# A change to a kernel

A Trainium2 kernel in raw Bass. Each change is traced through the code before it is run; then its result is given, and at the end why.

## The inputs

The reference program's inputs, by name, type and shape:

~~~text
r_dense_features: float32 [2048, 128]
ids: int32 [2048, 26]
tbl_0: float32 [1000, 128]
tbl_1: float32 [1250, 128]
tbl_2: float32 [1250, 128]
tbl_3: float32 [1250, 128]
tbl_4: float32 [1000, 128]
tbl_5: float32 [1250, 128]
tbl_6: float32 [12500, 128]
tbl_7: float32 [125000, 128]
tbl_8: float32 [1000, 128]
tbl_9: float32 [12500, 128]
tbl_10: float32 [1000, 128]
tbl_11: float32 [1250, 128]
tbl_12: float32 [1000, 128]
tbl_13: float32 [1250, 128]
tbl_14: float32 [1250, 128]
tbl_15: float32 [1250, 128]
tbl_16: float32 [1000, 128]
tbl_17: float32 [1000, 128]
tbl_18: float32 [12500, 128]
tbl_19: float32 [12500, 128]
tbl_20: float32 [1250, 128]
tbl_21: float32 [1000, 128]
tbl_22: float32 [1000, 128]
tbl_23: float32 [12500, 128]
tbl_24: float32 [1000, 128]
tbl_25: float32 [12500, 128]
W_top1: float32 [607, 512]
b_top1: float32 [512]
W_top2: float32 [512, 256]
b_top2: float32 [256]
W_top3: float32 [256, 1]
~~~

## The kernel

This version passes the check below.

~~~python
from contextlib import ExitStack
import numpy as np
import concourse.bass as bass
from concourse import mybir
P = 128
BATCH = 2048
D = 128
FIELDS = 26
FEATURES = FIELDS + 1
TILE = 256
TILES = BATCH // TILE
SUBS = TILE // P
H1, H2 = 512, 256
ONE_HOT = [0, 4, 8, 10, 12, 16, 17]
GATHERED = [f for f in range(FIELDS) if f not in ONE_HOT]
OH = len(ONE_HOT)
OH_ROWS = 1000
CHUNKS = 8
OH_P = OH_ROWS // CHUNKS
HALF = CHUNKS // 2
GATHERS = len(GATHERED)
WEIGHT_LOADS = 9
GROUP = 4
GROUPS = -(-GATHERS // GROUP)
FIRST_GROUP = GATHERS - (GROUPS - 1) * GROUP
TURN_SLOTS = 4
AHEAD = 2
BANK = 512
FPAD = 32
QUAD = 4
COLS = FEATURES - 1
QUADS = P // QUAD
PER = 8
GRAMS = QUADS // PER
ORDER = [0] + [1 + f for f in ONE_HOT] + [1 + f for f in GATHERED]
PAIRS = FEATURES * COLS // 2
STRIPS = [(i, 4, i + 4, FEATURES - i - 4) for i in range(0, FEATURES - 4, 4)]
CORNERS = [(i, min(3, FEATURES - 1 - i), i + 1, min(3, FEATURES - 1 - i)) for i in range(0, FEATURES - 1, 4)]
RECTS = [[STRIPS[0], STRIPS[4], CORNERS[6]], [STRIPS[1], STRIPS[3]], [STRIPS[2], STRIPS[5]] + CORNERS[:6]]
PAIR_CHUNKS = len(RECTS)
CHUNK_ROWS = [sum(n * m for _, n, _, m in rects) for rects in RECTS]
assert max(CHUNK_ROWS) <= P
def pair_start(i):
    return i * COLS - i * (i - 1) // 2
def lay_out_w1(w):
    chunks = []
    for rects in RECTS:
        chunk, at = np.zeros((P, w.shape[1]), w.dtype), 0
        for i0, n, j0, m in rects:
            for i in range(i0, i0 + n):
                for j in range(j0, j0 + m):
                    if i < j:
                        a, b = sorted((ORDER[i], ORDER[j]))
                        chunk[at] = w[D + pair_start(a) + b - a - 1]
                    at += 1
        chunks.append(chunk)
    return np.stack(chunks + [w[:D], w[D + PAIRS:]])
MOVES = sum(len(rects) for rects in RECTS)
F32 = mybir.dt.float32
F32R = mybir.dt.float32r
F16 = mybir.dt.float16
I32 = mybir.dt.int32
ALU = mybir.AluOpType
ACT = mybir.ActivationFunctionType
L1_BLOCKS = H1 // P
L2_BLOCKS = H2 // P
MLP_USES = L1_BLOCKS + L2_BLOCKS + 1
def build(nc, x_t, ids_gather, ids_one_hot, tables, w1, b1, w2, b2, w3, out):
    with ExitStack() as ctx:
        def sb(name, shape, dt=F32):
            return ctx.enter_context(nc.sbuf_tensor(name, shape, dt))
        def psum(name, shape):
            return ctx.enter_context(nc.psum_tensor(name, shape, F32))
        def sem(name):
            return ctx.enter_context(nc.semaphore(name))
        ident = sb("ident", [P, P])
        select = sb("select", [P, OH, P], F16)
        row_i = sb("row_i", [P, CHUNKS], I32)
        row_f = sb("row_f", [P, CHUNKS])
        table_parts = sb("table_parts", [P, 2, OH, CHUNKS, D], F32R)
        idx = [sb(f"idx{s}", [P, GATHERS], I32) for s in range(SUBS)]
        oh_ids_h = sb("oh_ids_h", [P, BATCH], F16)
        one_hot = sb("one_hot", [P, 2, CHUNKS, TILE], F32R)
        x_sb = sb("x_sb", [P, BATCH])
        rows = sb("rows", [P, SUBS, GATHERS, D])
        ET = sb("ET", [P, SUBS, QUADS, QUAD, FPAD])
        gram = sb("gram", [P, COLS, TILE])
        z = sb("z", [P, PAIR_CHUNKS, TILE])
        w1_sb = sb("w1_sb", [P, PAIR_CHUNKS + 1, H1])
        w2_sb = sb("w2_sb", [P, L1_BLOCKS, H2])
        w3_sb = sb("w3_sb", [P, L2_BLOCKS])
        b1_sb = sb("b1_sb", [P, L1_BLOCKS])
        b2_sb = sb("b2_sb", [P, L2_BLOCKS])
        h1 = sb("h1", [P, L1_BLOCKS, TILE])
        h2 = sb("h2", [P, L2_BLOCKS, TILE])
        y = sb("y", [1, BATCH])
        table_f32 = ET[:, :, :, :, :].rearrange("p s q r f -> p (s q r f)")[:, 0:OH * CHUNKS * D]
        oh_ids = gram[0:OH, 0:BATCH // TILE, :].rearrange("t j b -> t (j b)").bitcast(I32)
        w1_again = h1[:, 0:H1 // TILE, :].rearrange("p j b -> p (j b)")
        table_f32 = table_f32.rearrange("p (t c d) -> p t c d", t=OH, c=CHUNKS)
        ps_blocks = psum("ps_blocks", [P, TURN_SLOTS * GROUP, P])
        ps_turn = ps_blocks[:, :, :].rearrange("p (slot k) b -> p slot k b", k=GROUP)
        ps_gram = ps_blocks[:, :, :].rearrange("p (slot q) c -> p slot q c", q=PER)
        ps_ids = psum("ps_ids", [P, 2, BANK])
        ps_acc = psum("ps_acc", [P, 2, BANK])
        idx_in = [sem(f"idx_in{s}") for s in range(SUBS)]
        oh_ids_in = sem("oh_ids_in")
        x_in = sem("x_in")
        rows_in = [[sem(f"rows_in{s}_{g}") for g in range(GROUPS)] for s in range(SUBS)]
        w_in = sem("w_in")
        table_in = [sem(f"table_in{t}") for t in range(OH)]
        zeroed = sem("zeroed")
        consts = sem("consts")
        row_f_done = sem("row_f_done")
        ids_zero = sem("ids_zero")
        ids_cast = sem("ids_cast")
        part_hi = sem("part_hi")
        part_lo = sem("part_lo")
        pad_zero = sem("pad_zero")
        w1_summed = sem("w1_summed")
        ids_spread = sem("ids_spread")
        one_hot_done = sem("one_hot_done")
        half_done = sem("half_done")
        look_out = sem("look_out")
        turned = [sem(f"turned{s}") for s in range(SUBS)]
        turn_out = sem("turn_out")
        x_out = sem("x_out")
        gram_done = sem("gram_done")
        gram_out_dve = sem("gram_out_dve")
        gram_out_act = sem("gram_out_act")
        z_in = sem("z_in")
        z_last_in = sem("z_last_in")
        acc_done = sem("acc_done")
        acc_out = sem("acc_out")
        z_read = sem("z_read")
        y_out = sem("y_out")
        def static(i, *tiles):
            return isinstance(i, int) and i in tiles
        def group(g):
            return (FIRST_GROUP, 0) if g == 0 else (GROUP, FIRST_GROUP + (g - 1) * GROUP)
        def gram_block(s, g, r):
            at = s * P + r * QUADS + g * PER
            return (gram[0:COLS, :, at:at + PER],
                    ps_gram[r * FPAD:r * FPAD + COLS, g % 2, :, r * COLS:(r + 1) * COLS].rearrange("i q j -> i j q"))
        def moves(first, count):
            pairs = []
            for c, rects in enumerate(RECTS):
                p = 0
                for i0, n, j0, m in rects:
                    pairs.append((z[p:p + n * m, c, first:first + count],
                                  gram[i0:i0 + n, j0 - 1:j0 - 1 + m, first:first + count]))
                    p += n * m
            return pairs
        def columns(j):
            if not isinstance(j, int) or j < TILES - 1:
                return j * TILE, 0, TILE
            s = j - (TILES - 1)
            return (TILES - 1) * TILE + s * P, s * P, P
        def acc_slot(n):
            return (n + OH) % 2
        def by_sample(features):
            return features.rearrange("d s q r -> d s r q")
        def in_samples(source):
            return source.rearrange("d (s r q) -> d s r q", s=SUBS, r=QUAD)
        block = ctx.enter_context(nc.Block())
        @block.sync
        def _(sp):
            def load_idx(first, s):
                sp.dma_start(idx[s][:, :], ids_gather[bass.ds(first, P), :]).then_inc(idx_in[s], 16)
            def next_idx(i, s):
                first = sp.snap((i + 1) * TILE + s * P)
                sp.wait_ge(turned[s], GROUPS * (i + 1))
                load_idx(first, s)
            def move_pairs(i):
                copies = sp.snap(2 * SUBS * GRAMS * (i + 1))
                sp.wait_ge(gram_out_act, copies)
                sp.wait_ge(gram_out_dve, copies)
                if not static(i, 0):
                    sp.wait_ge(z_read, i)
                for to, source in moves(0, TILE):
                    sp.dma_start(to, source).then_inc(z_in, 16)
            def move_last_pairs():
                sp.wait_ge(z_read, TILES - 1)
                for s in range(SUBS):
                    copies = 2 * GRAMS * (SUBS * (TILES - 1) + s + 1)
                    sp.wait_ge(gram_out_act, copies)
                    sp.wait_ge(gram_out_dve, copies)
                    if s == 0:
                        for to, source in moves(0, P):
                            sp.dma_start(to, source).then_inc(z_in, 16)
                    else:
                        for to, source in moves(P, P)[0::2]:
                            sp.dma_start(to, source).then_inc(z_last_in, 16)
            for s in range(SUBS):
                load_idx(s * P, s)
            sp.dma_start(oh_ids[:, :], ids_one_hot).then_inc(oh_ids_in, 16)
            for t in range(OH):
                sp.dma_start(table_f32[0:OH_P, t, :, :], tables[ONE_HOT[t]].rearrange(
                    "(p c) d -> p c d", c=CHUNKS)).then_inc(table_in[t], 16)
            sp.dma_start(x_sb[:, :], x_t).then_inc(x_in, 16)
            for c in range(PAIR_CHUNKS + 1):
                sp.dma_start(w1_sb[:, c, :], w1[c, :, :]).then_inc(w_in, 16)
            sp.dma_start(w1_again, w1[PAIR_CHUNKS + 1, :, :]).then_inc(w_in, 16)
            sp.dma_start(w2_sb[:, :, :], w2.rearrange("(c p) n -> p c n", p=P)).then_inc(w_in, 16)
            sp.dma_start(w3_sb[:, :], w3).then_inc(w_in, 16)
            sp.dma_start(b1_sb[:, :], b1).then_inc(w_in, 16)
            sp.dma_start(b2_sb[:, :], b2).then_inc(w_in, 16)
            def tile(i):
                for s in range(SUBS):
                    next_idx(i, s)
                move_pairs(i)
            tile(0)
            with sp.Fori(1, TILES - 1) as i:
                tile(i)
            move_last_pairs()
        @block.gpsimd
        def _(pool):
            pool.memset(ident[:, :], 0.0).then_inc(zeroed, 1)
            pool.memset(select[:, :, :], 0.0).then_inc(zeroed, 1)
            pool.iota(row_i[:, :], pattern=[[1, CHUNKS]], base=0, channel_multiplier=CHUNKS).then_inc(consts, 1)
            pool.wait_ge(zeroed, 2)
            pool.affine_select(out=ident[:, :], in_=ident[:, :], compare_op=ALU.not_equal, fill=1.0, base=0,
                               pattern=[[-1, P]], channel_multiplier=1).then_inc(consts, 1)
            pool.affine_select(out=select[:, :, :], in_=select[:, :, :], compare_op=ALU.not_equal, fill=1.0,
                               base=0, pattern=[[-1, OH], [0, P]], channel_multiplier=1).then_inc(consts, 1)
            def gather(s):
                for n, f in enumerate(GATHERED):
                    pool.indirect_dma_start(
                        out=rows[:, s, n, :], out_offset=None, in_=tables[f],
                        in_offset=bass.IndirectOffsetOnAxis(ap=idx[s][:, n:n + 1], axis=0),
                    ).then_inc(rows_in[s][(n + GROUP - FIRST_GROUP) // GROUP], 16)
            for s in range(SUBS):
                pool.wait_ge(idx_in[s], 16)
                gather(s)
            landed = [pool.alloc_register(f"landed{s}") for s in range(SUBS)]
            for s in range(SUBS):
                pool.reg_mov(landed[s], 32)
            with pool.Fori(1, TILES) as i:
                for s in range(SUBS):
                    count = pool.snap(landed[s])
                    pool.wait_ge(turned[s], GROUPS * i)
                    pool.wait_ge(idx_in[s], count)
                    pool.reg_add(landed[s], landed[s], 16)
                    gather(s)
        @block.vector
        def _(dve):
            dve.memset(oh_ids_h[:, :], 0.0).then_inc(ids_zero, 1)
            dve.wait_ge(consts, 3)
            dve.tensor_copy(row_f[:, :], row_i[:, :]).then_inc(row_f_done, 1)
            dve.wait_ge(oh_ids_in, 16)
            dve.wait_ge(ids_zero, 1)
            dve.tensor_copy(oh_ids_h[0:OH, :], oh_ids[:, :]).then_inc(ids_cast, 1)
            dve.wait_ge(row_f_done, 1)
            def low_part(t):
                dve.wait_ge(part_hi, t + 1)
                dve.tensor_tensor(table_parts[0:OH_P, 1, t, :, :], table_f32[0:OH_P, t, :, :],
                                  table_parts[0:OH_P, 0, t, :, :], ALU.subtract).then_inc(part_lo, 1)
            def one_hots(i, ts):
                for t in ts:
                    dve.wait_ge(ids_spread, OH * i + t + 1)
                    for h in range(2):
                        if t >= 2:
                            dve.wait_ge(half_done, 2 * (OH * i + t - 2) + h + 1)
                        elif not static(i, 0) and t == 0 and h == 0:
                            dve.wait_ge(half_done, 2 * OH * i)
                        dve.tensor_tensor(
                            one_hot[0:OH_P, t % 2, h * HALF:(h + 1) * HALF, :],
                            ps_ids[0:OH_P, t % 2, 0:TILE].unsqueeze(1).to_broadcast([OH_P, HALF, TILE]),
                            row_f[0:OH_P, h * HALF:(h + 1) * HALF].unsqueeze(2).to_broadcast([OH_P, HALF, TILE]),
                            ALU.is_equal).then_inc(one_hot_done, 1)
            def gram_out(i, s):
                if s == 0 and not static(i, 0):
                    dve.wait_ge(z_in, 16 * MOVES * i)
                for g in range(GRAMS):
                    dve.wait_ge(gram_done, GRAMS * (SUBS * i + s) + g + 1)
                    for r in (0, 1):
                        dve.tensor_copy(*gram_block(s, g, r)).then_inc(gram_out_dve, 1)
            def tile(i, more=True):
                one_hots(i, range(AHEAD, OH))
                if static(i, 0):
                    dve.memset(ET[:, :, :, :, FEATURES:FPAD], 0.0).then_inc(pad_zero, 1)
                gram_out(i, 0)
                if more:
                    one_hots(i + 1, range(AHEAD))
                gram_out(i, 1)
                if static(i, 0):
                    dve.wait_ge(w_in, 16 * WEIGHT_LOADS)
                    dve.tensor_tensor(w1_sb[:, PAIR_CHUNKS, :], w1_sb[:, PAIR_CHUNKS, :], w1_again,
                                      ALU.add).then_inc(w1_summed, 1)
            for t in range(OH):
                if t < AHEAD:
                    one_hots(0, [t])
                low_part(t)
            dve.wait_ge(part_lo, OH)
            tile(0)
            with dve.Fori(1, TILES - 1) as i:
                tile(i)
            tile(TILES - 1, more=False)
        @block.scalar
        def _(act):
            for t in range(OH):
                act.wait_ge(table_in[t], 16)
                act.activation(table_parts[0:OH_P, 0, t, :, :], table_f32[0:OH_P, t, :, :], ACT.Copy).then_inc(part_hi, 1)
            act.wait_ge(x_in, 16)
            act.wait_ge(part_lo, OH)
            def dense_out(i):
                if not static(i, 0):
                    act.wait_ge(gram_done, SUBS * GRAMS * i)
                act.activation(by_sample(ET[:, :, :, :, 0]), in_samples(x_sb[:, bass.ds(i * TILE, TILE)]),
                               ACT.Copy).then_inc(x_out, 1)
            def looked_up_out(i, t):
                act.wait_ge(half_done, 2 * (OH * i + t + 1))
                act.activation(by_sample(ET[:, :, :, :, 1 + t]), in_samples(ps_acc[:, t % 2, 0:TILE]),
                               ACT.Copy).then_inc(look_out, 1)
            def turned_out(i, s, g):
                act.wait_ge(turned[s], GROUPS * i + g + 1)
                k, f = group(g)
                f += 1 + OH
                act.activation(ET[:, s, :, :, f:f + k].rearrange("d q r f -> d f r q"),
                               ps_turn[:, g % TURN_SLOTS, 0:k, :].rearrange("d f (r q) -> d f r q", q=QUADS),
                               ACT.Copy).then_inc(turn_out, 1)
            def gram_out(i, s, g):
                if s == 0 and g == 0 and not static(i, 0):
                    act.wait_ge(z_in, 16 * MOVES * i)
                act.wait_ge(gram_done, GRAMS * (SUBS * i + s) + g + 1)
                for r in (2, 3):
                    act.activation(*gram_block(s, g, r), ACT.Copy).then_inc(gram_out_act, 1)
            def relu(j, n, out, bias):
                act.wait_ge(acc_done, MLP_USES * j + n + 1)
                act.activation(out, ps_acc[:, acc_slot(n), 0:columns(j)[2]], ACT.Relu, bias=bias).then_inc(acc_out, 1)
            def layer_1_out(j, ms):
                for m in ms:
                    relu(j, m, h1[:, m, 0:columns(j)[2]], b1_sb[:, m:m + 1])
            def layer_2_out(j):
                for m in range(L2_BLOCKS):
                    relu(j, L1_BLOCKS + m, h2[:, m, 0:columns(j)[2]], b2_sb[:, m:m + 1])
            def layer_3_out(j):
                first, _, count = columns(j)
                act.wait_ge(acc_done, MLP_USES * (j + 1))
                act.activation(y[:, bass.ds(first, count)], ps_acc[0:1, acc_slot(MLP_USES - 1), 0:count],
                               ACT.Copy).then_inc(acc_out, 1)
            def tile(i, last=False):
                dense_out(i)
                for t in range(OH):
                    looked_up_out(i, t)
                    if 0 <= t - 1 < GROUPS:
                        turned_out(i, 0, t - 1)
                if static(i, 1):
                    act.wait_ge(w1_summed, 1)
                if not static(i, 0):
                    layer_1_out(i - 1, [0])
                for g in range(GRAMS):
                    gram_out(i, 0, g)
                if not static(i, 0):
                    layer_1_out(i - 1, range(1, L1_BLOCKS))
                for g in range(GROUPS):
                    turned_out(i, 1, g)
                if not static(i, 0) and not last:
                    layer_2_out(i - 1)
                for g in range(GRAMS):
                    if g == GRAMS - 1 and not static(i, 0) and not last:
                        layer_3_out(i - 1)
                    gram_out(i, 1, g)
            tile(0)
            act.wait_ge(w_in, 16 * WEIGHT_LOADS)
            with act.Fori(1, TILES - 1) as i:
                tile(i)
            tile(TILES - 1, last=True)
            act.wait_ge(gram_out_act, 2 * SUBS * GRAMS * TILES)
            act.wait_ge(gram_out_dve, 2 * SUBS * GRAMS * TILES)
            for to, source in moves(P, P)[1::2]:
                act.dma_start(to, source).then_inc(z_last_in, 16)
            layer_2_out(TILES - 2)
            layer_3_out(TILES - 2)
            for j in (TILES - 1, TILES):
                layer_1_out(j, range(L1_BLOCKS))
                layer_2_out(j)
                layer_3_out(j)
            act.wait_ge(acc_out, MLP_USES * (TILES + 1))
            act.dma_start(out.rearrange("b o -> o b"), y[:, :]).then_inc(y_out, 16)
            act.wait_ge(y_out, 16)
        @block.tensor
        def _(pe):
            def spread_ids(i, t):
                pe.matmul(ps_ids[0:OH_P, t % 2, 0:TILE], select[:, t, 0:OH_P], oh_ids_h[:, bass.ds(i * TILE, TILE)],
                          start=True, stop=True).then_inc(ids_spread, 1)
            def spread_ahead(i):
                if not static(i, 0):
                    pe.wait_ge(one_hot_done, 2 * OH * i)
                for t in range(2):
                    spread_ids(i, t)
            def look_up(i, t):
                if t >= 2:
                    pe.wait_ge(look_out, OH * i + t - 1)
                elif t == 0 and static(i, 1):
                    pe.wait_ge(look_out, OH)
                elif t == 0 and not static(i, 0):
                    pe.wait_ge(acc_out, MLP_USES * (i - 1))
                if static(i, 0):
                    pe.wait_ge(part_lo, t + 1)
                for h in range(2):
                    pe.wait_ge(one_hot_done, 2 * (OH * i + t) + h + 1)
                    for c in range(HALF):
                        for part in range(2):
                            last = pe.matmul(ps_acc[:, t % 2, 0:TILE], table_parts[0:OH_P, part, t, h * HALF + c, :],
                                             one_hot[0:OH_P, t % 2, h * HALF + c, :], start=(h + c + part == 0),
                                             stop=(h == 1 and c == HALF - 1 and part == 1))
                    last.then_inc(half_done, 1)
                if t + 2 < OH:
                    spread_ids(i, t + 2)
            def turn(i, s, g):
                if g >= TURN_SLOTS:
                    pe.wait_ge(turn_out, GROUPS * (SUBS * i + s) + g + 1 - TURN_SLOTS)
                elif g == 0 and not (static(i, 0) and s == 0):
                    pe.wait_ge(gram_out_dve, 2 * GRAMS * (SUBS * i + s))
                    pe.wait_ge(gram_out_act, 2 * GRAMS * (SUBS * i + s))
                count, f = group(g)
                pe.wait_ge(rows_in[s][g], 16 * count * (i + 1))
                for k in range(count):
                    last = pe.transpose(ps_turn[:, g % TURN_SLOTS, k, :], rows[:, s, f + k, :], ident[:, :])
                last.then_inc(turned[s], 1)
            def grams(i, s, g):
                if s == 0 and g == 0:
                    pe.wait_ge(x_out, i + 1)
                    pe.wait_ge(look_out, OH * (i + 1))
                if g == 0:
                    pe.wait_ge(turn_out, GROUPS * (SUBS * i + s + 1))
                elif g >= 2:
                    pe.wait_ge(gram_out_dve, 2 * (GRAMS * (SUBS * i + s) + g - 1))
                    pe.wait_ge(gram_out_act, 2 * (GRAMS * (SUBS * i + s) + g - 1))
                for q in range(PER):
                    quad = ET[:, s, g * PER + q, :, :]
                    last = pe.matmul(ps_gram[:, g % 2, q, 0:QUAD * COLS], quad, quad[:, :, 1:FEATURES],
                                     start=True, stop=True)
                last.then_inc(gram_done, 1)
            def layer_1(j, ms):
                first, at, count = columns(j)
                lone = isinstance(j, int) and j >= TILES - 1
                for m in ms:
                    if m >= 2:
                        pe.wait_ge(acc_out, MLP_USES * j + m - 1)
                    elif lone:
                        pe.wait_ge(acc_out, MLP_USES * j)
                    else:
                        pe.wait_ge(look_out, OH * (j + 2) - 1 + m)
                    w = slice(m * P, (m + 1) * P)
                    pe.matmul(ps_acc[:, acc_slot(m), 0:count], w1_sb[:, PAIR_CHUNKS, w], x_sb[:, bass.ds(first, count)],
                              start=True, stop=False)
                    if m == 0 and lone and j == TILES:
                        pe.wait_ge(z_last_in, 16 * MOVES)
                    elif m == 0:
                        pe.wait_ge(z_in, 16 * MOVES * (j + 1))
                    for c, k in enumerate(CHUNK_ROWS):
                        last = pe.matmul(ps_acc[:, acc_slot(m), 0:count], w1_sb[0:k, c, w], z[0:k, c, at:at + count],
                                         start=False, stop=(c == PAIR_CHUNKS - 1))
                    last.then_inc(acc_done, 1)
            def layer_2(j):
                count = columns(j)[2]
                for m in range(L2_BLOCKS):
                    pe.wait_ge(acc_out, MLP_USES * j + L1_BLOCKS)
                    for c in range(L1_BLOCKS):
                        last = pe.matmul(ps_acc[:, acc_slot(L1_BLOCKS + m), 0:count], w2_sb[:, c, m * P:(m + 1) * P],
                                         h1[:, c, 0:count], start=(c == 0), stop=(c == L1_BLOCKS - 1))
                        if m == 0 and c == 0:
                            last.then_inc(z_read, 1)
                    last.then_inc(acc_done, 1)
            def layer_3(j):
                count = columns(j)[2]
                pe.wait_ge(acc_out, MLP_USES * (j + 1) - 1)
                for c in range(L2_BLOCKS):
                    last = pe.matmul(ps_acc[0:1, acc_slot(MLP_USES - 1), 0:count], w3_sb[:, c:c + 1], h2[:, c, 0:count],
                                     start=(c == 0), stop=(c == L2_BLOCKS - 1))
                last.then_inc(acc_done, 1)
            def tile(i, last=False):
                for t in range(OH):
                    look_up(i, t)
                    if 0 <= t - 1 < GROUPS:
                        turn(i, 0, t - 1)
                if not last:
                    spread_ahead(i + 1)
                if static(i, 0):
                    pe.wait_ge(pad_zero, 1)
                else:
                    layer_1(i - 1, [0])
                for g in range(GRAMS):
                    grams(i, 0, g)
                if not static(i, 0):
                    layer_1(i - 1, range(1, L1_BLOCKS))
                for g in range(GROUPS):
                    turn(i, 1, g)
                if not static(i, 0) and not last:
                    layer_2(i - 1)
                for g in range(GRAMS):
                    if g == GRAMS - 1 and not static(i, 0) and not last:
                        layer_3(i - 1)
                    grams(i, 1, g)
            pe.wait_ge(consts, 3)
            pe.wait_ge(ids_cast, 1)
            spread_ahead(0)
            tile(0)
            pe.wait_ge(x_in, 16)
            pe.wait_ge(w_in, 16 * WEIGHT_LOADS)
            pe.wait_ge(w1_summed, 1)
            with pe.Fori(1, TILES - 1) as i:
                tile(i)
            tile(TILES - 1, last=True)
            layer_2(TILES - 2)
            layer_3(TILES - 2)
            for j in (TILES - 1, TILES):
                layer_1(j, range(L1_BLOCKS))
                layer_2(j)
                layer_3(j)
def kernel(**inputs):
    import concourse.bacc as bacc
    from concourse.bass_utils import run_bass_kernel_spmd
    nc = bacc.Bacc("TRN2", target_bir_lowering=False, num_devices=1)
    arrays = {}
    def given(name, array):
        arrays[name] = np.ascontiguousarray(array)
        return nc.dram_tensor(name, arrays[name].shape, mybir.dt.from_np(arrays[name].dtype), kind="ExternalInput").ap()
    ids = np.asarray(inputs["ids"])
    x_t = given("x_t", np.asarray(inputs["r_dense_features"]).T)
    ids_gather = given("ids_gather", ids[:, GATHERED])
    ids_one_hot = given("ids_one_hot", ids[:, ONE_HOT].T)
    tables = [given(f"tbl_{f}", np.asarray(inputs[f"tbl_{f}"])) for f in range(FIELDS)]
    w1 = given("w1", lay_out_w1(np.asarray(inputs["W_top1"])))
    b1 = given("b1", np.asarray(inputs["b_top1"]).reshape(L1_BLOCKS, P).T)
    w2 = given("w2", np.asarray(inputs["W_top2"]))
    b2 = given("b2", np.asarray(inputs["b_top2"]).reshape(L2_BLOCKS, P).T)
    w3 = given("w3", np.asarray(inputs["W_top3"]).reshape(L2_BLOCKS, P).T)
    out = nc.dram_tensor("out", (BATCH, 1), F32, kind="ExternalOutput").ap()
    build(nc, x_t, ids_gather, ids_one_hot, tables, w1, b1, w2, b2, w3, out)
    r = run_bass_kernel_spmd(nc, [arrays], core_ids=[0])
    return r.results[0]["out"]
~~~

## The check

Each version is built for the chip and then run in the instruction-level simulator with its race detector on. The run must end, and the outputs must be finite and agree with the reference within bounds. A version can fail by a data race, a semaphore race, a deadlock, NaN or inf, wrong values, a read of memory that it has not written, or a refusal by the build. The simulator fills memory that was never written with NaN and refuses most reads of bytes that still belong to an earlier tile. The race detector takes semaphore waits and drains, with what follows from them, as order. Queue order serves between TensorE's matmuls and transposes, except in the row-tile case below; on another engine it does not order a compute instruction's write after an earlier compute instruction's read, whatever the distance. It also counts as data races, when nothing orders them, two engines on one PSUM bank and 32-partition quadrant, reads included; two matmuls from different row tiles of one tiling mode into one bank and quadrant; and two Pool instructions in which different Q7 cores both read or both write the same 16 partitions, the cores being counted from each operand's start partition. A wait on an engine's compute instruction covers its earlier compute instructions. Most reads of SBUF or PSUM bytes last written under another tensor's name are refused, padding included.

## Change 1, to the kernel above

~~~diff
--- before.py
+++ after.py
@@ -19,7 +19,7 @@
 OH_P = OH_ROWS // CHUNKS
 HALF = CHUNKS // 2
 GATHERS = len(GATHERED)
-WEIGHT_LOADS = 9
+WEIGHT_LOADS = 7
 GROUP = 4
 GROUPS = -(-GATHERS // GROUP)
 FIRST_GROUP = GATHERS - (GROUPS - 1) * GROUP
@@ -39,7 +39,8 @@
 RECTS = [[STRIPS[0], STRIPS[4], CORNERS[6]], [STRIPS[1], STRIPS[3]], [STRIPS[2], STRIPS[5]] + CORNERS[:6]]
 PAIR_CHUNKS = len(RECTS)
 CHUNK_ROWS = [sum(n * m for _, n, _, m in rects) for rects in RECTS]
-assert max(CHUNK_ROWS) <= P
+Z_ROWS = max(CHUNK_ROWS)
+assert Z_ROWS <= P and Z_ROWS == CHUNK_ROWS[-1]
 def pair_start(i):
     return i * COLS - i * (i - 1) // 2
 def lay_out_w1(w):
@@ -56,6 +57,7 @@
         chunks.append(chunk)
     return np.stack(chunks + [w[:D], w[D + PAIRS:]])
 MOVES = sum(len(rects) for rects in RECTS)
+LAST_BY_POOL = 4
 F32 = mybir.dt.float32
 F32R = mybir.dt.float32r
 F16 = mybir.dt.float16
@@ -64,6 +66,7 @@
 ACT = mybir.ActivationFunctionType
 L1_BLOCKS = H1 // P
 L2_BLOCKS = H2 // P
+PART_PRODUCTS = [(0, 0), (1, 0), (0, 1)]
 MLP_USES = L1_BLOCKS + L2_BLOCKS + 1
 def build(nc, x_t, ids_gather, ids_one_hot, tables, w1, b1, w2, b2, w3, out):
     with ExitStack() as ctx:
@@ -86,17 +89,21 @@
         ET = sb("ET", [P, SUBS, QUADS, QUAD, FPAD])
         gram = sb("gram", [P, COLS, TILE])
         z = sb("z", [P, PAIR_CHUNKS, TILE])
-        w1_sb = sb("w1_sb", [P, PAIR_CHUNKS + 1, H1])
-        w2_sb = sb("w2_sb", [P, L1_BLOCKS, H2])
+        z_parts = sb("z_parts", [P, 2, PAIR_CHUNKS, TILE], F32R)
+        w1_dense = sb("w1_dense", [P, H1])
+        w1_parts = sb("w1_parts", [P, 2, PAIR_CHUNKS, H1], F32R)
+        w2_parts = sb("w2_parts", [P, 2, L1_BLOCKS, H2], F32R)
         w3_sb = sb("w3_sb", [P, L2_BLOCKS])
         b1_sb = sb("b1_sb", [P, L1_BLOCKS])
         b2_sb = sb("b2_sb", [P, L2_BLOCKS])
         h1 = sb("h1", [P, L1_BLOCKS, TILE])
-        h2 = sb("h2", [P, L2_BLOCKS, TILE])
-        y = sb("y", [1, BATCH])
+        h1_parts = sb("h1_parts", [P, 2, L1_BLOCKS, TILE], F32R)
+        h2 = h1[:, 0:L2_BLOCKS, :]
+        y = x_sb[0:1, :]
         table_f32 = ET[:, :, :, :, :].rearrange("p s q r f -> p (s q r f)")[:, 0:OH * CHUNKS * D]
         oh_ids = gram[0:OH, 0:BATCH // TILE, :].rearrange("t j b -> t (j b)").bitcast(I32)
-        w1_again = h1[:, 0:H1 // TILE, :].rearrange("p j b -> p (j b)")
+        gram_room = gram[:, BATCH // TILE:BATCH // TILE + 3 * H1 // TILE, :].rearrange("p (n j) b -> p n (j b)", n=3)
+        w1_again = gram_room[:, 2, :]
         table_f32 = table_f32.rearrange("p (t c d) -> p t c d", t=OH, c=CHUNKS)
         ps_blocks = psum("ps_blocks", [P, TURN_SLOTS * GROUP, P])
         ps_turn = ps_blocks[:, :, :].rearrange("p (slot k) b -> p slot k b", k=GROUP)
@@ -107,6 +114,7 @@
         oh_ids_in = sem("oh_ids_in")
         x_in = sem("x_in")
         rows_in = [[sem(f"rows_in{s}_{g}") for g in range(GROUPS)] for s in range(SUBS)]
+        w_dense_in = sem("w_dense_in")
         w_in = sem("w_in")
         table_in = [sem(f"table_in{t}") for t in range(OH)]
         zeroed = sem("zeroed")
@@ -130,9 +138,14 @@
         gram_out_act = sem("gram_out_act")
         z_in = sem("z_in")
         z_last_in = sem("z_last_in")
+        z_pool_in = sem("z_pool_in")
+        z_hi = sem("z_hi")
+        z_lo = sem("z_lo")
+        w_hi = sem("w_hi")
+        w_lo = sem("w_lo")
+        h1_lo = sem("h1_lo")
         acc_done = sem("acc_done")
         acc_out = sem("acc_out")
-        z_read = sem("z_read")
         y_out = sem("y_out")
         def static(i, *tiles):
             return isinstance(i, int) and i in tiles
@@ -151,11 +164,11 @@
                                   gram[i0:i0 + n, j0 - 1:j0 - 1 + m, first:first + count]))
                     p += n * m
             return pairs
-        def columns(j):
-            if not isinstance(j, int) or j < TILES - 1:
-                return j * TILE, 0, TILE
-            s = j - (TILES - 1)
-            return (TILES - 1) * TILE + s * P, s * P, P
+        w1_rooms = [z[:, 0:H1 // TILE, :].rearrange("p c b -> p (c b)"), gram_room[:, 0, :], gram_room[:, 1, :]]
+        weight_pieces = [(w1_rooms[c], w1_parts[:, :, c, :]) for c in (1, 2, 0)]
+        weight_pieces.append((h1[:, :, :].rearrange("p c b -> p (c b)"),
+                              w2_parts[:, :, :, :].rearrange("p part c n -> p part (c n)")))
+        IN_GRAM = 2
         def acc_slot(n):
             return (n + OH) % 2
         def by_sample(features):
@@ -172,15 +185,17 @@
                 sp.wait_ge(turned[s], GROUPS * (i + 1))
                 load_idx(first, s)
             def move_pairs(i):
+                if static(i, 0):
+                    sp.wait_ge(w_lo, IN_GRAM + 1)
                 copies = sp.snap(2 * SUBS * GRAMS * (i + 1))
                 sp.wait_ge(gram_out_act, copies)
                 sp.wait_ge(gram_out_dve, copies)
                 if not static(i, 0):
-                    sp.wait_ge(z_read, i)
+                    sp.wait_ge(z_lo, i)
                 for to, source in moves(0, TILE):
                     sp.dma_start(to, source).then_inc(z_in, 16)
             def move_last_pairs():
-                sp.wait_ge(z_read, TILES - 1)
+                sp.wait_ge(z_lo, TILES - 1)
                 for s in range(SUBS):
                     copies = 2 * GRAMS * (SUBS * (TILES - 1) + s + 1)
                     sp.wait_ge(gram_out_act, copies)
@@ -189,7 +204,7 @@
                         for to, source in moves(0, P):
                             sp.dma_start(to, source).then_inc(z_in, 16)
                     else:
-                        for to, source in moves(P, P)[0::2]:
+                        for to, source in moves(P, P)[LAST_BY_POOL:]:
                             sp.dma_start(to, source).then_inc(z_last_in, 16)
             for s in range(SUBS):
                 load_idx(s * P, s)
@@ -198,10 +213,11 @@
                 sp.dma_start(table_f32[0:OH_P, t, :, :], tables[ONE_HOT[t]].rearrange(
                     "(p c) d -> p c d", c=CHUNKS)).then_inc(table_in[t], 16)
             sp.dma_start(x_sb[:, :], x_t).then_inc(x_in, 16)
-            for c in range(PAIR_CHUNKS + 1):
-                sp.dma_start(w1_sb[:, c, :], w1[c, :, :]).then_inc(w_in, 16)
-            sp.dma_start(w1_again, w1[PAIR_CHUNKS + 1, :, :]).then_inc(w_in, 16)
-            sp.dma_start(w2_sb[:, :, :], w2.rearrange("(c p) n -> p c n", p=P)).then_inc(w_in, 16)
+            sp.dma_start(w1_dense[:, :], w1[PAIR_CHUNKS, :, :]).then_inc(w_dense_in, 16)
+            sp.dma_start(w1_again, w1[PAIR_CHUNKS + 1, :, :]).then_inc(w_dense_in, 16)
+            for c in (1, 2, 0):
+                sp.dma_start(w1_rooms[c], w1[c, :, :]).then_inc(w_in, 16)
+            sp.dma_start(h1[:, :, :], w2.rearrange("(c p) n -> p c n", p=P)).then_inc(w_in, 16)
             sp.dma_start(w3_sb[:, :], w3).then_inc(w_in, 16)
             sp.dma_start(b1_sb[:, :], b1).then_inc(w_in, 16)
             sp.dma_start(b2_sb[:, :], b2).then_inc(w_in, 16)
@@ -242,6 +258,11 @@
                     pool.wait_ge(idx_in[s], count)
                     pool.reg_add(landed[s], landed[s], 16)
                     gather(s)
+            pool.wait_ge(z_lo, TILES - 1)
+            pool.wait_ge(gram_out_act, 2 * SUBS * GRAMS * TILES)
+            pool.wait_ge(gram_out_dve, 2 * SUBS * GRAMS * TILES)
+            for to, source in moves(P, P)[:LAST_BY_POOL]:
+                pool.dma_start(to, source).then_inc(z_pool_in, 16)
         @block.vector
         def _(dve):
             dve.memset(oh_ids_h[:, :], 0.0).then_inc(ids_zero, 1)
@@ -249,7 +270,8 @@
             dve.tensor_copy(row_f[:, :], row_i[:, :]).then_inc(row_f_done, 1)
             dve.wait_ge(oh_ids_in, 16)
             dve.wait_ge(ids_zero, 1)
-            dve.tensor_copy(oh_ids_h[0:OH, :], oh_ids[:, :]).then_inc(ids_cast, 1)
+            for part in (slice(0, TILE), slice(TILE, BATCH)):
+                dve.tensor_copy(oh_ids_h[0:OH, part], oh_ids[:, part]).then_inc(ids_cast, 1)
             dve.wait_ge(row_f_done, 1)
             def low_part(t):
                 dve.wait_ge(part_hi, t + 1)
@@ -275,27 +297,48 @@
                     dve.wait_ge(gram_done, GRAMS * (SUBS * i + s) + g + 1)
                     for r in (0, 1):
                         dve.tensor_copy(*gram_block(s, g, r)).then_inc(gram_out_dve, 1)
+            def cut_weights(pieces):
+                for n in pieces:
+                    weights, parts = weight_pieces[n]
+                    dve.wait_ge(w_hi, n + 1)
+                    dve.tensor_tensor(parts[:, 1, :], weights, parts[:, 0, :], ALU.subtract).then_inc(w_lo, 1)
+            def cut_z(j):
+                dve.wait_ge(z_hi, j + 1)
+                dve.tensor_tensor(z_parts[0:Z_ROWS, 1, :, :], z[0:Z_ROWS, :, :], z_parts[0:Z_ROWS, 0, :, :],
+                                  ALU.subtract).then_inc(z_lo, 1)
+            def cut_h1(j):
+                for m in range(L1_BLOCKS):
+                    dve.wait_ge(acc_out, MLP_USES * j + m + 1)
+                    dve.tensor_tensor(h1_parts[:, 1, m, :], h1[:, m, :], h1_parts[:, 0, m, :],
+                                      ALU.subtract).then_inc(h1_lo, 1)
             def tile(i, more=True):
                 one_hots(i, range(AHEAD, OH))
                 if static(i, 0):
-                    dve.memset(ET[:, :, :, :, FEATURES:FPAD], 0.0).then_inc(pad_zero, 1)
+                    dve.wait_ge(w_dense_in, 32)
+                    dve.tensor_tensor(w1_dense[:, :], w1_dense[:, :], w1_again, ALU.add).then_inc(w1_summed, 1)
+                    cut_weights(range(IN_GRAM))
+                    dve.wait_ge(w1_summed, 1)
+                    dve.wait_ge(w_lo, IN_GRAM)
+                else:
+                    cut_z(i - 1)
                 gram_out(i, 0)
+                if not static(i, 0):
+                    cut_h1(i - 1)
                 if more:
                     one_hots(i + 1, range(AHEAD))
                 gram_out(i, 1)
                 if static(i, 0):
-                    dve.wait_ge(w_in, 16 * WEIGHT_LOADS)
-                    dve.tensor_tensor(w1_sb[:, PAIR_CHUNKS, :], w1_sb[:, PAIR_CHUNKS, :], w1_again,
-                                      ALU.add).then_inc(w1_summed, 1)
+                    cut_weights(range(IN_GRAM, len(weight_pieces)))
             for t in range(OH):
                 if t < AHEAD:
                     one_hots(0, [t])
                 low_part(t)
-            dve.wait_ge(part_lo, OH)
             tile(0)
             with dve.Fori(1, TILES - 1) as i:
                 tile(i)
             tile(TILES - 1, more=False)
+            cut_z(TILES - 1)
+            cut_h1(TILES - 1)
         @block.scalar
         def _(act):
             for t in range(OH):
@@ -303,6 +346,9 @@
                 act.activation(table_parts[0:OH_P, 0, t, :, :], table_f32[0:OH_P, t, :, :], ACT.Copy).then_inc(part_hi, 1)
             act.wait_ge(x_in, 16)
             act.wait_ge(part_lo, OH)
+            act.activation(ET[:, :, :, :, FEATURES:FPAD].rearrange("d s q r f -> d (s q r) f"),
+                           ident[:, 0:1].unsqueeze(2).to_broadcast([P, SUBS * P, FPAD - FEATURES]),
+                           ACT.Copy).then_inc(pad_zero, 1)
             def dense_out(i):
                 if not static(i, 0):
                     act.wait_ge(gram_done, SUBS * GRAMS * i)
@@ -325,19 +371,29 @@
                 act.wait_ge(gram_done, GRAMS * (SUBS * i + s) + g + 1)
                 for r in (2, 3):
                     act.activation(*gram_block(s, g, r), ACT.Copy).then_inc(gram_out_act, 1)
-            def relu(j, n, out, bias):
-                act.wait_ge(acc_done, MLP_USES * j + n + 1)
-                act.activation(out, ps_acc[:, acc_slot(n), 0:columns(j)[2]], ACT.Relu, bias=bias).then_inc(acc_out, 1)
-            def layer_1_out(j, ms):
-                for m in ms:
-                    relu(j, m, h1[:, m, 0:columns(j)[2]], b1_sb[:, m:m + 1])
+            def cut_weights(n):
+                weights, parts = weight_pieces[n]
+                act.activation(parts[:, 0, :], weights, ACT.Copy).then_inc(w_hi, 1)
+            def cut_z(j):
+                act.wait_ge(z_in, 16 * MOVES * (j + 1))
+                if static(j, TILES - 1):
+                    act.wait_ge(z_last_in, 16 * (MOVES - LAST_BY_POOL))
+                    act.wait_ge(z_pool_in, 16 * LAST_BY_POOL)
+                act.activation(z_parts[0:Z_ROWS, 0, :, :], z[0:Z_ROWS, :, :], ACT.Copy).then_inc(z_hi, 1)
+            def relu(n, out, bias):
+                return act.activation(out, ps_acc[:, acc_slot(n), 0:TILE], ACT.Relu, bias=bias)
+            def layer_1_out(j):
+                for m in range(L1_BLOCKS):
+                    act.wait_ge(acc_done, MLP_USES * j + m + 1)
+                    relu(m, h1[:, m, :], b1_sb[:, m:m + 1])
+                    relu(m, h1_parts[:, 0, m, :], b1_sb[:, m:m + 1]).then_inc(acc_out, 1)
             def layer_2_out(j):
                 for m in range(L2_BLOCKS):
-                    relu(j, L1_BLOCKS + m, h2[:, m, 0:columns(j)[2]], b2_sb[:, m:m + 1])
+                    act.wait_ge(acc_done, MLP_USES * j + L1_BLOCKS + m + 1)
+                    relu(L1_BLOCKS + m, h2[:, m, :], b2_sb[:, m:m + 1]).then_inc(acc_out, 1)
             def layer_3_out(j):
-                first, _, count = columns(j)
                 act.wait_ge(acc_done, MLP_USES * (j + 1))
-                act.activation(y[:, bass.ds(first, count)], ps_acc[0:1, acc_slot(MLP_USES - 1), 0:count],
+                act.activation(y[:, bass.ds(j * TILE, TILE)], ps_acc[0:1, acc_slot(MLP_USES - 1), 0:TILE],
                                ACT.Copy).then_inc(acc_out, 1)
             def tile(i, last=False):
                 dense_out(i)
@@ -345,14 +401,21 @@
                     looked_up_out(i, t)
                     if 0 <= t - 1 < GROUPS:
                         turned_out(i, 0, t - 1)
-                if static(i, 1):
+                    n = t - (OH - len(weight_pieces))
+                    if static(i, 0) and n >= 0:
+                        if n == 0:
+                            act.wait_ge(w_in, 16 * WEIGHT_LOADS)
+                        cut_weights(n)
+                if static(i, 0):
                     act.wait_ge(w1_summed, 1)
-                if not static(i, 0):
-                    layer_1_out(i - 1, [0])
+                    act.wait_ge(w_lo, IN_GRAM)
+                else:
+                    act.wait_ge(w_lo, len(weight_pieces))
+                    cut_z(i - 1)
                 for g in range(GRAMS):
                     gram_out(i, 0, g)
                 if not static(i, 0):
-                    layer_1_out(i - 1, range(1, L1_BLOCKS))
+                    layer_1_out(i - 1)
                 for g in range(GROUPS):
                     turned_out(i, 1, g)
                 if not static(i, 0) and not last:
@@ -362,21 +425,16 @@
                         layer_3_out(i - 1)
                     gram_out(i, 1, g)
             tile(0)
-            act.wait_ge(w_in, 16 * WEIGHT_LOADS)
             with act.Fori(1, TILES - 1) as i:
                 tile(i)
             tile(TILES - 1, last=True)
-            act.wait_ge(gram_out_act, 2 * SUBS * GRAMS * TILES)
-            act.wait_ge(gram_out_dve, 2 * SUBS * GRAMS * TILES)
-            for to, source in moves(P, P)[1::2]:
-                act.dma_start(to, source).then_inc(z_last_in, 16)
             layer_2_out(TILES - 2)
             layer_3_out(TILES - 2)
-            for j in (TILES - 1, TILES):
-                layer_1_out(j, range(L1_BLOCKS))
-                layer_2_out(j)
-                layer_3_out(j)
-            act.wait_ge(acc_out, MLP_USES * (TILES + 1))
+            cut_z(TILES - 1)
+            layer_1_out(TILES - 1)
+            layer_2_out(TILES - 1)
+            layer_3_out(TILES - 1)
+            act.wait_ge(acc_out, MLP_USES * TILES)
             act.dma_start(out.rearrange("b o -> o b"), y[:, :]).then_inc(y_out, 16)
             act.wait_ge(y_out, 16)
         @block.tensor
@@ -392,10 +450,6 @@
             def look_up(i, t):
                 if t >= 2:
                     pe.wait_ge(look_out, OH * i + t - 1)
-                elif t == 0 and static(i, 1):
-                    pe.wait_ge(look_out, OH)
-                elif t == 0 and not static(i, 0):
-                    pe.wait_ge(acc_out, MLP_USES * (i - 1))
                 if static(i, 0):
                     pe.wait_ge(part_lo, t + 1)
                 for h in range(2):
@@ -433,42 +487,45 @@
                     last = pe.matmul(ps_gram[:, g % 2, q, 0:QUAD * COLS], quad, quad[:, :, 1:FEATURES],
                                      start=True, stop=True)
                 last.then_inc(gram_done, 1)
-            def layer_1(j, ms):
-                first, at, count = columns(j)
-                lone = isinstance(j, int) and j >= TILES - 1
-                for m in ms:
+            def layer_1_dense(j, m):
+                if m >= 2:
+                    pe.wait_ge(acc_out, MLP_USES * j + m - 1)
+                elif static(j, TILES - 1):
+                    pe.wait_ge(acc_out, MLP_USES * j)
+                else:
+                    pe.wait_ge(look_out, OH * (j + 2) - 1 + m)
+                pe.matmul(ps_acc[:, acc_slot(m), 0:TILE], w1_dense[:, m * P:(m + 1) * P],
+                          x_sb[:, bass.ds(j * TILE, TILE)], start=True, stop=False)
+            def layer_1_pairs(j, m):
+                if m == 0:
+                    pe.wait_ge(z_lo, j + 1)
+                for c, k in enumerate(CHUNK_ROWS):
+                    for w_part, z_part in PART_PRODUCTS:
+                        last = pe.matmul(ps_acc[:, acc_slot(m), 0:TILE], w1_parts[0:k, w_part, c, m * P:(m + 1) * P],
+                                         z_parts[0:k, z_part, c, :], start=False,
+                                         stop=(c == PAIR_CHUNKS - 1 and (w_part, z_part) == PART_PRODUCTS[-1]))
+                last.then_inc(acc_done, 1)
+            def layer_1(j):
+                for m in range(L1_BLOCKS):
                     if m >= 2:
-                        pe.wait_ge(acc_out, MLP_USES * j + m - 1)
-                    elif lone:
-                        pe.wait_ge(acc_out, MLP_USES * j)
-                    else:
-                        pe.wait_ge(look_out, OH * (j + 2) - 1 + m)
-                    w = slice(m * P, (m + 1) * P)
-                    pe.matmul(ps_acc[:, acc_slot(m), 0:count], w1_sb[:, PAIR_CHUNKS, w], x_sb[:, bass.ds(first, count)],
-                              start=True, stop=False)
-                    if m == 0 and lone and j == TILES:
-                        pe.wait_ge(z_last_in, 16 * MOVES)
-                    elif m == 0:
-                        pe.wait_ge(z_in, 16 * MOVES * (j + 1))
-                    for c, k in enumerate(CHUNK_ROWS):
-                        last = pe.matmul(ps_acc[:, acc_slot(m), 0:count], w1_sb[0:k, c, w], z[0:k, c, at:at + count],
-                                         start=False, stop=(c == PAIR_CHUNKS - 1))
-                    last.then_inc(acc_done, 1)
+                        layer_1_dense(j, m)
+                    layer_1_pairs(j, m)
             def layer_2(j):
-                count = columns(j)[2]
+                pe.wait_ge(acc_out, MLP_USES * j + L1_BLOCKS - 1)
                 for m in range(L2_BLOCKS):
-                    pe.wait_ge(acc_out, MLP_USES * j + L1_BLOCKS)
                     for c in range(L1_BLOCKS):
-                        last = pe.matmul(ps_acc[:, acc_slot(L1_BLOCKS + m), 0:count], w2_sb[:, c, m * P:(m + 1) * P],
-                                         h1[:, c, 0:count], start=(c == 0), stop=(c == L1_BLOCKS - 1))
-                        if m == 0 and c == 0:
-                            last.then_inc(z_read, 1)
+                        if m == 0:
+                            pe.wait_ge(h1_lo, L1_BLOCKS * j + c + 1)
+                        for w_part, h_part in PART_PRODUCTS:
+                            last = pe.matmul(ps_acc[:, acc_slot(L1_BLOCKS + m), 0:TILE],
+                                             w2_parts[:, w_part, c, m * P:(m + 1) * P], h1_parts[:, h_part, c, :],
+                                             start=(c == 0 and (w_part, h_part) == PART_PRODUCTS[0]),
+                                             stop=(c == L1_BLOCKS - 1 and (w_part, h_part) == PART_PRODUCTS[-1]))
                     last.then_inc(acc_done, 1)
             def layer_3(j):
-                count = columns(j)[2]
                 pe.wait_ge(acc_out, MLP_USES * (j + 1) - 1)
                 for c in range(L2_BLOCKS):
-                    last = pe.matmul(ps_acc[0:1, acc_slot(MLP_USES - 1), 0:count], w3_sb[:, c:c + 1], h2[:, c, 0:count],
+                    last = pe.matmul(ps_acc[0:1, acc_slot(MLP_USES - 1), 0:TILE], w3_sb[:, c:c + 1], h2[:, c, :],
                                      start=(c == 0), stop=(c == L2_BLOCKS - 1))
                 last.then_inc(acc_done, 1)
             def tile(i, last=False):
@@ -481,11 +538,13 @@
                 if static(i, 0):
                     pe.wait_ge(pad_zero, 1)
                 else:
-                    layer_1(i - 1, [0])
+                    pe.wait_ge(w_lo, len(weight_pieces))
+                    for m in range(2):
+                        layer_1_dense(i - 1, m)
                 for g in range(GRAMS):
                     grams(i, 0, g)
                 if not static(i, 0):
-                    layer_1(i - 1, range(1, L1_BLOCKS))
+                    layer_1(i - 1)
                 for g in range(GROUPS):
                     turn(i, 1, g)
                 if not static(i, 0) and not last:
@@ -494,9 +553,12 @@
                     if g == GRAMS - 1 and not static(i, 0) and not last:
                         layer_3(i - 1)
                     grams(i, 1, g)
+                if not static(i, 0) and not last:
+                    pe.wait_ge(acc_out, MLP_USES * i)
             pe.wait_ge(consts, 3)
             pe.wait_ge(ids_cast, 1)
             spread_ahead(0)
+            pe.wait_ge(ids_cast, 2)
             tile(0)
             pe.wait_ge(x_in, 16)
             pe.wait_ge(w_in, 16 * WEIGHT_LOADS)
@@ -506,10 +568,11 @@
             tile(TILES - 1, last=True)
             layer_2(TILES - 2)
             layer_3(TILES - 2)
-            for j in (TILES - 1, TILES):
-                layer_1(j, range(L1_BLOCKS))
-                layer_2(j)
-                layer_3(j)
+            for m in range(2):
+                layer_1_dense(TILES - 1, m)
+            layer_1(TILES - 1)
+            layer_2(TILES - 1)
+            layer_3(TILES - 1)
 def kernel(**inputs):
     import concourse.bacc as bacc
     from concourse.bass_utils import run_bass_kernel_spmd
~~~

### Trace

1. Hunks in order.
- Constants: `WEIGHT_LOADS` 7, `Z_ROWS`, `LAST_BY_POOL`, `PART_PRODUCTS`.
- Buffers: `w1_sb`/`w2_sb` give way to `w1_dense`, `w1_parts`, `w2_parts`. `z_parts` and `h1_parts` are new. `h2` becomes a view of `h1`, `y` a view of `x_sb`, and `w1_again` a view of `gram`.
- Semaphores: `w_dense_in`, `z_pool_in`, `z_hi`, `z_lo`, `w_hi`, `w_lo`, `h1_lo` are added, `z_read` goes.
- `columns` goes; `w1_rooms` and `weight_pieces` use `z`, `gram`, `h1` as staging.
- sync: moves wait on `z_lo`; weight loads go to the rooms. gpsimd: four last moves.
- vector: split id cast, cuts of weights, z and h1; the pad memset and a `part_lo` wait go.
- scalar: pad write, high parts, double relu, one final tile.
- tensor: three products per chunk, dense part ahead of grams, two waits in `look_up` go, one at the tile end comes.

2. Space, bytes per partition. ident 512, select 1792, row_i/row_f 64, table_parts 57344, idx 152, oh_ids_h 4096, one_hot 16384, x_sb 8192, rows 19456, ET 32768, gram 26624, z 3072: 170456. The rest: z_parts 6144, w1_dense 2048, w1_parts 12288, w2_parts 8192, small ones 32, h1 4096, h1_parts 8192: 40992. Total 211448. The Trainium skill's SBUF page leaves about 208 KiB = 212992 after the descriptor scratch. The margin is about 1,400 bytes; rounding each small tensor up to 128 bytes costs about 650, so it fits, tightly.

3. Shapes. Chunk rows: 92+28+4 = 124, 76+44 = 120, 60+12+54 = 126. `Z_ROWS == CHUNK_ROWS[-1]` holds. `MOVES` is 3+2+8 = 13. `w_in` gets three w1 chunks, w2, w3, b1, b2 = 7. Rooms are 512 or 1024 floats, matching the parts.

4. Does `z[0:Z_ROWS, :, :]` read unwritten rows? Moves leave rows 124–125 of chunk 0 and 120–125 of chunk 1 alone. `w1_rooms[0]` is `z[:, 0:2, :]`, so the w1 load fills those on all partitions under the name `z`. Chunk 2 has all 126 rows moved. The products use `z_parts[0:k, ...]`, so stale rows never count.

5. The pad: `ident[:, 0:1]` broadcast to `[P, 256, 5]` is not all zero; partition 0 holds 1.0. Does this harm the values? Pad features 27–31 stand only in the stationary `quad`, so they make rows r*32+27 and up. `gram_block` reads rows up to `r * FPAD + COLS`, 26 of them, and the moving side is `1:FEATURES`. The ones reach rows nobody copies. The pad write follows `act.wait_ge(part_lo, OH)`, after all reads of `table_f32`; DVE had passed `consts` 3 by then, so ident is complete.

6. Staging in `gram`. oh_ids takes columns 0–7, the rooms 8–13. DVE overwrites them in `gram_out(0, 0)` after `w1_summed` 1 and `w_lo` 2; its earlier id casts are covered because `gram_done` comes from PE after `ids_cast` 2. ACT waits for the same two before its own gram writes, and its room reads precede `w_hi`, which DVE waited for. Moves into z wait `w_lo` 3, the piece staged in z. Closed by `sp.wait_ge(w_lo, IN_GRAM + 1)`.

7. Staging in `h1`. ACT first writes h1 in tile 1, after `act.wait_ge(w_lo, len(weight_pieces))` = 4. DVE's low cut of w2 is then done. PE waits for the same value before reading parts.

8. Tile 0 for a cycle: DVE finishes one_hots(0, 2..6), then waits `w_hi` 1, 2. ACT gives those after t = 3, 4, needing `half_done`, which needs nothing of DVE after those one_hots and the low parts. `w_hi` 3, 4 come at t = 5, 6, before DVE asks for them. No cycle.

9. Middle tile i = 3, j = 2. ACT `cut_z(2)` waits `z_in` 16·13·3; SP issued those after tile 2's copies and `z_lo` 2. DVE `cut_z` then raises `z_lo` to 3, and PE pairs wait 3. DVE does gram_out(3,0) before cut_h1, so PE's grams advance. ACT relu follows its gram_out(3,0). cut_h1 raises `h1_lo` to 12 and PE layer_2 waits 9..12. Is z_parts overwritten under PE? ACT's next cut_z follows `layer_1_out(2)`, whose `acc_done` 7·2+4 covers PE's pair reads; DVE writes low after `z_hi`.

10. PSUM slots: dense m=0 is slot 1, waiting `look_out` 7·4−1 = 27 (t=5 out); m=1 is slot 0, waiting 28. Each has its own bank across the grams, so the open groups do not clear each other, as the PSUM page of the Trainium skill requires. m=2 and m=3 wait `acc_out` 7j+1, 7j+2. layer_2 m=0 uses slot 1 after 7j+3; m=1 uses slot 0, and h1_lo 4j+4 implies 7j+4. layer_3, slot 1, waits 7j+6. Every count agrees with 4+2+1 increments.

11. The removed waits in `look_up`. Tile 1 after tile 0: `grams(0, 0, 0)` already waited `look_out` 7. Later tiles: `pe.wait_ge(acc_out, MLP_USES * i)` ends tile i, and ACT's `layer_3_out(i - 1)` precedes its last gram_out, so it is reachable. Tile 6 ends on 42 before look_up(7, 0).

12. h2 over h1: ACT writes h2 after `acc_done` of layer_2, and PE had waited for all four `h1_lo`. The next h1 write waits for the next layer 1, after layer_3 on PE. `y` over x_sb row 0: ACT writes tile j's columns after `acc_done` 7(j+1); PE's dense reads precede it, and PE passed `x_out` j+1, which orders ACT's own earlier read.

13. The last tile: SP sends 13 first-half moves and 9 second-half; Pool sends 4 after `z_lo` 7 and all copies. cut_z(7) waits `z_in` 1664, `z_last_in` 144, `z_pool_in` 64. dense(7) waits `acc_out` 49; ACT does layer_2_out(6), layer_3_out(6) first. Output waits 56 = 7·8.

14. Operands: both matmul sides of each split product are F32R; DVE's two SBUF inputs start at partition 0. Dropping low·low loses little.

15. No fault found. The riskiest access is the reuse of h1 as w2's room, then h1, then h2, closed by `act.wait_ge(w_lo, len(weight_pieces))` and the `h1_lo` waits. What remains is the narrow SBUF margin. A pass is expected.

Verdict before the run: it passes the check (chance of passing: 84 in 100).

### Result

The version passed the check.

## Why change 1 passed

A near version failed with a data race:

~~~text
PsumBankConflict: PSUM bank conflict (core 0): Activation READ(ps_acc) and the earlier PE WRITE(ps_acc) both use PSUM bank 7, partitions 0-31, and nothing orders them: the earlier instruction is PE instruction #2276 and engine Activation is only synchronized with PE instructions through #2260.
Prior Instruction I-2329 :  PE Matmult out=[dt.float32@ps_acc_set+512:[[1024, 128], [1, 256]]] in=[dt.float32r@h1_parts_set+1280:[[2048, 128], [1, 256]], dt.float32r@w2_parts_set+256:[[2048, 128], [1, 128]]] start_tensor_calc=False stop_tensor_calc=False tile_size=(128, 128) tile_position=(0, 0) 
[cut]
~~~

From that version to this one:

~~~diff
--- before.py
+++ after.py
@@ -512,4 +512,5 @@
                     layer_1_pairs(j, m)
             def layer_2(j):
+                pe.wait_ge(acc_out, MLP_USES * j + L1_BLOCKS - 1)
                 for m in range(L2_BLOCKS):
                     for c in range(L1_BLOCKS):
~~~

The easiest place to break is `ps_acc` slot 1 at the start of `layer_2`. `acc_slot(2)` and `acc_slot(4)` are both 1, so layer 2's first block overwrites the bank that held layer-1 block 2, which ACT reads in two `relu` calls. The second call raises `acc_out` to 7j+3. `pe.wait_ge(acc_out, MLP_USES * j + L1_BLOCKS - 1)` waits for exactly that.

The `h1_lo` waits come too late to replace it: c=0 and c=1 imply only `acc_out` 7j+1 and 7j+2, and c=2 is the first to imply 7j+3.

The near version lacks only this line. The prior write printed goes to `ps_acc_set+512` (slot 1, bank 7), with `h1_parts_set+1280` (low part, c=1) and `w2_parts_set+256` (high part, c=1, m=0). The reader's line is cut; it is likely a block-2 `relu` of tile 7. There, block 3's ten matmuls and six of layer 2 follow block 2's last, which matches #2260 to #2276. In earlier tiles `turn` g=4 waits for `turn_out`, which follows `layer_1_out` on ACT.

The rule, that two engines on one bank and quadrant need an order, is stated by the check and by the Trainium skill's PSUM page. The chip was not run.

The trace in hindsight. The forecast was right. Step 10 decided it: "layer_2 m=0 uses slot 1 after 7j+3" is the order that the near version loses, and m=1 on slot 0 is covered because `h1_lo` 4j+4 implies `acc_out` 7j+4. The recount agrees: chunk rows 124, 120 and 126, 211448 bytes, `z_in` 1664, `z_last_in` 144, `z_pool_in` 64, final `acc_out` 56. Step 15 named the reuse of `h1` as the riskiest access, while the near run points to the PSUM slot that step 10 had closed. The pass settles the doubt over the SBUF margin in step 2, whose rounding to 128 bytes was an assumption about the allocator.

To carry over. When a matmul's inputs get per-block waits, check separately that its output bank's last reader is covered before the first block's `start` write. Do this also for the final tile, where the intervening work that gave an order in the loop is absent.
